# A change to a kernel

A Trainium2 kernel in Tile for eight cores. Each change is traced through the code before it is run; then its result is given, and at the end why.

## The inputs

From the reference program:

~~~python
kernel_name = 'mk_prb_d1_jaxref_r8_c2dca7'
_drawn_inputs = setup_float32
def setup_float32(seed: int=0):
    np.random.seed(seed)
    _w = jnp.asarray
    def _L0_attn_setup():
        import math
        import jax, jax.numpy as jnp
        import numpy as np
        B, S, D, H = (1, 256, 256, 16)
        HD = D // H
        SCALE = HD ** (-0.5)
        EPS = 1e-05
        def _layernorm(y, w, b):
            mu = jnp.mean(y, -1, keepdims=True)
            var = jnp.mean((y - mu) ** 2, -1, keepdims=True)
            return (y - mu) * jax.lax.rsqrt(var + EPS) * w + b
        key = jax.random.key(0)
        ks = jax.random.split(key, 8)
        std = D ** (-0.5)
        return {'x': jax.random.normal(ks[0], (B, S, D), jnp.float32), 'wq': jax.random.normal(ks[1], (D, D), jnp.float32) * std, 'wk': jax.random.normal(ks[2], (D, D), jnp.float32) * std, 'wv': jax.random.normal(ks[3], (D, D), jnp.float32) * std, 'wg': jax.random.normal(ks[4], (D, D), jnp.float32) * std, 'wo': jax.random.normal(ks[5], (D, D), jnp.float32) * std, 'ln_w': jnp.ones((D,), jnp.float32), 'ln_b': jnp.zeros((D,), jnp.float32)}
    _L0_attn_in = _L0_attn_setup()
    def _L0_ffn_setup():
        import jax, jax.numpy as jnp
        import numpy as np
        B, S, H = (1, 64, 256)
        I = 192
        E = 32
        K = 4
        SCALE = 1.8
        key = jax.random.key(0)
        ks = jax.random.split(key, 9)
        init = lambda k, shape: jax.random.normal(k, shape, jnp.float32) * (1.0 / np.sqrt(shape[-1]))
        return {'x': jax.random.normal(ks[0], (B, S, H), jnp.float32), 'router_w': init(ks[1], (E, H)), 'router_b': jnp.zeros((E,), jnp.float32), 'gate_w': init(ks[2], (E, I, H)), 'up_w': init(ks[3], (E, I, H)), 'down_w': init(ks[4], (E, H, I)), 'shared_gate_w': init(ks[5], (I, H)), 'shared_up_w': init(ks[6], (I, H)), 'shared_down_w': init(ks[7], (H, I))}
    _L0_ffn_in = _L0_ffn_setup()
    _d = {'L0_attn_x': _L0_attn_in['x'], 'L0_attn_wq': _L0_attn_in['wq'], 'L0_attn_wk': _L0_attn_in['wk'], 'L0_attn_wv': _L0_attn_in['wv'], 'L0_attn_wg': _L0_attn_in['wg'], 'L0_attn_wo': _L0_attn_in['wo'], 'L0_attn_ln_w': _L0_attn_in['ln_w'], 'L0_attn_ln_b': _L0_attn_in['ln_b'], 'L0_ffn_router_w': _L0_ffn_in['router_w'], 'L0_ffn_router_b': _L0_ffn_in['router_b'], 'L0_ffn_gate_w': _L0_ffn_in['gate_w'], 'L0_ffn_up_w': _L0_ffn_in['up_w'], 'L0_ffn_down_w': _L0_ffn_in['down_w'], 'L0_ffn_shared_gate_w': _L0_ffn_in['shared_gate_w'], 'L0_ffn_shared_up_w': _L0_ffn_in['shared_up_w'], 'L0_ffn_shared_down_w': _L0_ffn_in['shared_down_w']}
    _x0 = _d['L0_attn_x']
    _d['L0_attn_x'] = jax.random.normal(jax.random.fold_in(jax.random.key(0), 1), (2, 512, 256), dtype=_x0.dtype)
    del _x0
    return _d
def setup_float32(seed=0):
    import zlib
    import numpy as np
    out = dict(_drawn_inputs(seed))
    spreads = {'L0_attn_ln_w': (1.0, 0.2), 'L0_attn_ln_b': (0.0, 0.1), 'L0_ffn_router_b': (0.0, 0.1)}
    factors = {}
    for name, (base, spread) in spreads.items():
        noise = np.random.default_rng([zlib.crc32(name.encode()), seed]).standard_normal(out[name].shape)
        drawn = base * np.exp(spread * noise) if base else spread * noise
        out[name] = jnp.asarray(drawn.astype(out[name].dtype))
    for name, factor in factors.items():
        out[name] = (out[name] * factor).astype(out[name].dtype)
    return out
def setup_inputs():
    return {k: jnp.asarray(v).astype(jnp.bfloat16) for k, v in setup_float32(0).items()}
~~~

## The kernel

This version passes the check below.

~~~python
import math
from contextlib import ExitStack
import numpy as np
import ml_dtypes
import concourse.bass as bass
from concourse import mybir
BF = mybir.dt.bfloat16
F32 = mybir.dt.float32
I32 = mybir.dt.int32
ACT = mybir.ActivationFunctionType
ALU = mybir.AluOpType
SH = ("core_a", "core_b", "hbm")
GROUP = [list(range(8))]
NE, CAP, EPS = 32, 32, 1e-5
ENG = {getattr(mybir.EngineType, n) for n in ("PE", "Activation", "DVE", "Pool", "SP")}
def input_shard_spec():
    return {
        "L0_ffn_gate_w": (SH, None, None),
        "L0_ffn_up_w": (SH, None, None),
        "L0_ffn_down_w": (SH, None, None),
    }
def _consts():
    p = np.arange(128)
    tri = (p[:, None] < p[None, :]).astype(np.float32)
    causal = (p[:, None] <= p[None, :]).astype(np.float32)
    ident = np.eye(128, dtype=np.float32)
    iota1 = np.broadcast_to(np.arange(CAP, dtype=np.float32) - 256.0, (128, CAP))
    blk = (p[:, None] // 16 == p[None, :] // 16).astype(np.float32)
    lin = np.linspace(np.float32(math.log(1 / 32)), np.float32(math.log(1 / 64)), 16)
    gam = 1.0 - np.exp(lin.astype(np.float64))
    t = np.arange(128)
    dq = np.zeros((128, 2, 128))
    dke = np.zeros((128, 2, 128))
    dko = np.zeros((128, 2, 128))
    for m in range(2):
        h = (m * 128 + p) // 16
        g = gam[h][:, None]
        dq[:, m] = g ** t[None, :] * 0.25
        dk = g ** (-t[None, :].astype(np.float64))
        ev = (h % 2 == 0)[:, None]
        dke[:, m] = dk * ev
        dko[:, m] = dk * (~ev)
    first = np.concatenate([tri - 256.0 * ident, iota1], 1)
    dv = gam[None, :] ** (128.0 - p[:, None])
    second = np.concatenate(
        [causal, blk, dq.reshape(128, 256), dke.reshape(128, 256), dko.reshape(128, 256), dv], 1
    )
    cf = np.zeros((8, 8, 16, 16, 16))
    for r in range(8):
        for i in range(r % 4):
            for d in range(16):
                cf[r, r // 4 * 4 + i, d, :, d] = gam ** (128.0 * (r % 4 - i - 1))
    bf = ml_dtypes.bfloat16
    return first.astype(bf), second.astype(bf), cf.reshape(8, 128, 256).astype(bf)
def kernel(tc, ins, outs):
    nc = tc.nc
    c1, c2, dwn = _consts()
    consts = [nc.inline_tensor(c, name=n) for c, n in ((c1, "kc_first"), (c2, "kc_second"), (dwn, "kc_prev"))]
    with (
        tc.sbuf_pool(name="sb", bufs=1) as sb,
        tc.psum_pool(name="pp", bufs=8) as pp,
        tc.manual_schedule(engines=ENG),
        ExitStack() as stack,
    ):
        _body(tc, nc, ins, outs, consts, sb, pp, stack)
def _body(tc, nc, ins, outs, consts, sb, pp, stack):
    x = ins["L0_attn_x"].rearrange("b s d -> (b s) d")
    out = outs[0].rearrange("b s d -> (b s) d")
    c1d, c2d, dwd = consts
    def T(shape, dt=BF, name=None):
        return sb.tile(shape, dt, name=name)
    def PS(dt=F32):
        return pp.tile([128, 512 if dt == F32 else 1024], dt, name="ps", tag="ps")
    def V(out, in0, in1, op):
        return nc.vector.tensor_tensor(out=out, in0=in0, in1=in1, op=op)
    mm, tp_ = nc.tensor.matmul, nc.tensor.transpose
    xs = T([128, 8, 256], name="xs")
    xr = x.rearrange("(n p) d -> p n d", p=128)
    rw = T([NE, 256], name="rw")
    bb = T([128, NE], name="bb")
    k1 = T([128, 128 + CAP], name="k1")
    gu = T([128, 2, 2, 768], name="gu")
    dA = T([128, 1024], name="dA")
    dB = T([128, 1024], name="dB")
    wg = T([128, 2, 256], name="wg")
    wo = T([128, 2, 256], name="wo")
    wn = T([128, 3, 2, 256], name="wn")
    def ldx(eng, a):
        eng.dma_start(out=xs[:, a:a + 2, :], in_=xr[:, a:a + 2, :])
    def ldw(eng, i, n):
        eng.dma_start(out=wn[:, i], in_=ins["L0_attn_" + n].rearrange("(b p) d -> p b d", p=128))
    epst = T([128, 1], F32, name="epst")
    nc.vector.memset(epst[:], EPS)
    nones = T([128, 128], name="nones")
    nc.vector.memset(nones[:], -1.0 / 256)
    def keep_warm(n):
        fin = PS()
        for _ in range(n):
            mm(fin[:, 0:128], lhsT=nones[:], rhs=nones[:], start=True, stop=True)
    keep_warm(2)
    pid_p = nc.tensor.partition_id()
    pid_v = nc.vector.partition_id()
    wA = T([128, 2, NE], name="wA")
    wB = T([128, 2, NE], F32, name="wB")
    wC = T([128, 2, NE], name="wC")
    wD = T([128, 2, NE], name="wD")
    warm = T([128, 1], F32, name="warm")
    k2 = T([128, 1040], name="k2")
    causal, blkm = k2[:, 0:128], k2[:, 128:256]
    dq, dke, dko, dv = k2[:, 256:512], k2[:, 512:768], k2[:, 768:1024], k2[:, 1024:1040]
    cf = T([128, 256], name="cf")
    sgn = T([96, 2, 2, 256], name="sgn")
    sdn = T([128, 2, 192], name="sdn")
    lnn = T([128, 2, 2], name="lnn")
    lnf = T([128, 2, 2], F32, name="lnf")
    tri, iota1 = k1[:, 0:128], k1[:, 128:128 + CAP]
    ldx(nc.sync, 0)
    ldx(nc.scalar, 2)
    nc.scalar.activation(out=warm[:], in_=epst[:], func=ACT.Silu)
    ldx(nc.sync, 4)
    ldx(nc.gpsimd, 6)
    nc.scalar.dma_start(out=rw[:], in_=ins["L0_ffn_router_w"][:, :])
    nc.sync.dma_start(out=k1[:], in_=c1d[:, :])
    nc.sync.dma_start(out=bb[:], in_=ins["L0_ffn_router_b"][:].partition_broadcast(128))
    ldw(nc.scalar, 0, "wq")
    nc.sync.dma_start(out=sdn[:], in_=ins["L0_ffn_shared_down_w"].rearrange("(b p) i -> p b i", p=128))
    tr = nc.sync.dma_start_transpose
    tr(out=gu[:, 1], in_=ins["L0_ffn_gate_w"].rearrange("e i h -> (e i) h"))
    tr(out=gu[:, 0], in_=ins["L0_ffn_up_w"].rearrange("e i h -> (e i) h"))
    dwr = ins["L0_ffn_down_w"].rearrange("e h i -> (e h) i")
    tr(out=dA[:].unsqueeze(1), in_=dwr[:, 0:128])
    tr(out=dB[:].unsqueeze(1), in_=dwr[:, 64:192])
    tr(out=wg[:], in_=ins["L0_attn_wg"][:, :])
    tr(out=wo[:], in_=ins["L0_attn_wo"][:, :])
    for m in range(4):
        nc.sync.dma_start(out=lnn[m % 2 * 64:m % 2 * 64 + 64, 0, m // 2:m // 2 + 1], in_=ins["L0_attn_ln_w"][m * 64:(m + 1) * 64].unsqueeze(1))
    for m in range(2):
        nc.sync.dma_start(out=lnn[:, 1, m:m + 1], in_=ins["L0_attn_ln_b"][m * 128:(m + 1) * 128].unsqueeze(1))
    ones = T([128, 128], name="ones")
    nc.gpsimd.memset(ones[:], 1.0)
    ident = T([128, 128], name="ident")
    nc.gpsimd.affine_select(out=ident[:], in_=ones[:], pattern=[[-1, 128]], compare_op=ALU.is_equal, fill=0.0, base=0, channel_multiplier=1)
    ident = ident[:]
    nhalf = T([128, 4], F32, name="nhalf")
    nc.gpsimd.memset(nhalf[:], -0.5)
    ldw(nc.gpsimd, 1, "wk")
    ldw(nc.gpsimd, 2, "wv")
    nc.gpsimd.dma_start(out=sgn[:, 0], in_=ins["L0_ffn_shared_gate_w"].rearrange("(b p) d -> p b d", p=96))
    nc.gpsimd.dma_start(out=sgn[:, 1], in_=ins["L0_ffn_shared_up_w"].rearrange("(b p) d -> p b d", p=96))
    pid_g = nc.gpsimd.partition_id()
    hA = T([128, 4, 2, 128], name="hA")
    hB = T([128, 4, 2, 128], name="hB")
    nc.vector.memset(hB[0:64].rearrange("p e c s -> p (e c s)"), 0.0)
    xT = T([128, 2, 2, 512], name="xT")
    st = T([128, 8, 6], F32, name="st")
    mv = T([128, 8, 2], F32, name="mv")
    std = T([128, 8], F32, name="std")
    rstd = T([128, 8], F32, name="rstd")
    nmr = T([128, 8], F32, name="nmr")
    zs = T([128, 8, NE], F32, name="zs")
    m8 = T([128, 8, 8], F32, name="m8")
    mk = T([128, 8, NE], name="mk")
    disp = T([128, 8, 4, CAP], name="disp")
    xn = T([128, 8, 256], name="xn")
    poss = {}
    wqkv = T([128, 2, 768], name="wqkv")
    wq, wkv = wqkv[:, :, 0:256], wqkv[:, :, 256:768]
    lgs = {}
    rtb = {}
    def router_w_t0():
        rtb[1] = rt = PS(BF)
        for k in range(2):
            tp_(rt[:, k * NE:(k + 1) * NE], rw[:, k * 128:(k + 1) * 128], ident[0:NE, 0:NE])
    def router_w_t1():
        nc.vector.tensor_copy(wA[:].rearrange("p k e -> p (k e)"), rtb[1][:, 0:2 * NE])
    def router_w_b():
        wb = PS()
        for i in range(2):
            for k in range(2):
                mm(wb[:, i * NE:(i + 1) * NE], lhsT=nones[:], rhs=wA[:, k, :], start=k == 0, stop=k == 1)
        rtb[0] = wb
    def router_w_c():
        V(wB[:].rearrange("p k e -> p (k e)"), rtb[0][:, 0:2 * NE], wA[:].rearrange("p k e -> p (k e)"), ALU.add)
    def router_w_d():
        nc.scalar.copy(wC[:], wB[:])
    def router_w_e():
        V(wD[:], wB[:], wC[:], ALU.subtract)
    txs = {}
    def x_transpose(hf):
        tx = PS(BF)
        for k in range(2):
            for j in range(4):
                tp_(tx[:, (k * 4 + j) * 128:(k * 4 + j + 1) * 128], xs[:, hf * 4 + j, k * 128:(k + 1) * 128], ident)
        txs[hf] = tx
    def x_evac(hf):
        nc.scalar.copy(xT[:, hf].rearrange("p k t -> p (k t)"), txs[hf][:])
    def bn(j):
        nc.vector.bn_stats(out=st[:, j, :], in_=xs[:, j, :])
    def ag(j):
        nc.vector.bn_aggr(out=mv[:, j, :], in_=st[:, j, :])
    def rstdev(hf):
        j0 = hf * 4
        nc.vector.tensor_scalar(out=std[:, j0:j0 + 4], in0=mv[:, j0:j0 + 4, 1], scalar1=EPS, scalar2=None, op0=ALU.add)
        nc.gpsimd.tensor_tensor(out=rstd[:, j0:j0 + 4], in0=std[:, j0:j0 + 4], in1=nhalf[:], op=ALU.pow)
    def logits(hf):
        lg = PS()
        for j in range(4):
            for i, w in enumerate((wC, wD)):
                for k in range(2):
                    mm(lg[:, j * NE:(j + 1) * NE], lhsT=xT[:, hf, k, j * 128:(j + 1) * 128], rhs=w[:, k, :],
                       start=(i == 0 and k == 0), stop=(i == 1 and k == 1))
        lgs[hf] = lg
    def norm_coef(hf):
        j0 = hf * 4
        nc.vector.scalar_tensor_tensor(out=nmr[:, j0:j0 + 4], in0=mv[:, j0:j0 + 4, 0], scalar=-1.0, in1=rstd[:, j0:j0 + 4], op0=ALU.mult, op1=ALU.mult)
    def norm_act(j):
        nc.scalar.activation(out=xn[:, j, :], in_=xs[:, j, :], func=ACT.Identity, scale=rstd[:, j:j + 1], bias=nmr[:, j:j + 1])
    def norm_pool(j):
        nc.gpsimd.tensor_scalar(out=xn[:, j, :], in0=xs[:, j, :], scalar1=rstd[:, j:j + 1], scalar2=nmr[:, j:j + 1], op0=ALU.mult, op1=ALU.add)
    def zh(hf):
        return zs[:, hf * 4:hf * 4 + 4, :]
    def z_scale(hf):
        V(zh(hf), lgs[hf][:, 0:4 * NE].rearrange("p (j e) -> p j e", e=NE), rstd[:, hf * 4:hf * 4 + 4].unsqueeze(2).to_broadcast([128, 4, NE]), ALU.mult)
    def z_bias(hf):
        V(zh(hf), zh(hf), bb[:].unsqueeze(1).to_broadcast([128, 4, NE]), ALU.add)
    def z_max(hf):
        for j in range(hf * 4, hf * 4 + 4):
            nc.vector.max(out=m8[:, j, :], in_=zs[:, j, :])
    def z_mask(hf):
        V(mk[:, hf * 4:hf * 4 + 4], zh(hf), m8[:, hf * 4:hf * 4 + 4, 3:4].to_broadcast([128, 4, NE]), ALU.is_ge)
        positions(hf)
    def positions(hf):
        poss[hf] = PS()
        mm(poss[hf][:, 0:128], lhsT=tri, rhs=mk[:, hf * 4:hf * 4 + 4].rearrange("p j e -> p (j e)"), start=True, stop=True)
    def dispatch(hf, slots, c=0, n=4):
        j0 = hf * 4 + c
        p3 = poss[hf][:, 0:128].rearrange("p (j e) -> p j e", e=NE)
        V(disp[:, j0:j0 + n],
          p3[:, c:c + n, bass.ds(pid_v * 4, 4)].unsqueeze(3).to_broadcast([128, n, 4, CAP]),
          slots.unsqueeze(1).unsqueeze(1).to_broadcast([128, n, 4, CAP]), ALU.is_equal)
    xTa = T([128, 2, 128], name="xTa")
    own_x = T([128, 256], name="own_x")
    lo = T([128, NE], F32, name="lo")
    mo8 = T([128, 8], F32, name="mo8")
    pmo = T([128, NE], name="pmo")
    th = T([128, NE], F32, name="th")
    den = T([128, NE], F32, name="den")
    ex = T([128, NE], F32, name="ex")
    exm = T([128, NE], F32, name="exm")
    ssum = T([128, 1], F32, name="ssum")
    rsum = T([128, 1], F32, name="rsum")
    cmb = T([128, NE], name="cmb")
    po = T([128, 8, 8, 16], name="po")
    pw = T([128, 8, 8, 16], name="pw")
    pwT = T([128, 8, 128], name="pwT")
    def combine_a(pmp):
        nc.vector.tensor_copy(lo[:].unsqueeze(1), zs[:, bass.ds(pid_v, 1), :])
        nc.vector.tensor_copy(pmo[:], pmp[:, 0:NE])
        nc.vector.max(out=mo8[:], in_=lo[:])
        nc.vector.tensor_scalar(out=lo[:], in0=lo[:], scalar1=mo8[:, 0:1], scalar2=None, op0=ALU.subtract)
    def bc4(a, e):
        return a[:].rearrange("p (r e) -> p e r", e=4)[:, e].unsqueeze(1).unsqueeze(3).to_broadcast([128, 2, 8, 16])
    def combine_po(es, slots):
        io = slots.rearrange("p (ch a) -> p ch a", a=16).unsqueeze(2).to_broadcast([128, 2, 8, 16])
        for e in es:
            nc.vector.tensor_tensor(out=po[:, e * 2:e * 2 + 2], in0=bc4(pmo, e), in1=io, op=ALU.is_equal)
    def combine_pw(es):
        for e in es:
            nc.gpsimd.tensor_tensor(out=pw[:, e * 2:e * 2 + 2], in0=po[:, e * 2:e * 2 + 2], in1=bc4(cmb, e), op=ALU.mult)
    def combine_th():
        nc.scalar.activation(out=th[:], in_=lo[:], func=ACT.Tanh, scale=0.5)
    def combine_1():
        nc.vector.tensor_scalar(out=den[:], in0=th[:], scalar1=-1.0, scalar2=1.0, op0=ALU.mult, op1=ALU.add)
    def combine_2():
        nc.vector.reciprocal(den[:], den[:])
    def combine_3():
        nc.vector.scalar_tensor_tensor(out=ex[:], in0=th[:], scalar=1.0, in1=den[:], op0=ALU.add, op1=ALU.mult)
    def combine_4():
        nc.vector.scalar_tensor_tensor(out=exm[:], in0=pmo[:], scalar=0.0, in1=ex[:], op0=ALU.is_lt, op1=ALU.mult, accum_out=ssum[:])
    def combine_5():
        nc.vector.reciprocal(rsum[:], ssum[:])
    def combine_6():
        nc.vector.tensor_scalar(out=cmb[:], in0=exm[:], scalar1=rsum[:], scalar2=1.8, op0=ALU.mult, op1=ALU.mult)
    def combine_tp(half):
        pt = PS(BF)
        for i in range(4):
            tp_(pt[:, i * 128:(i + 1) * 128], pw[:, half * 4 + i].rearrange("p r a -> p (r a)"), ident)
        return pt
    def combine_tc(half, pt):
        nc.scalar.copy(pwT[:, half * 4:half * 4 + 4].rearrange("p b t -> p (b t)"), pt[:, 0:512])
    def combine_t(half):
        combine_tc(half, combine_tp(half))
    sgu = T([128, 2, 2, 2, 96], name="sgu")
    sd = T([96, 2, 256], name="sd")
    sA = T([96, 256], name="sA")
    hs = T([96, 256], name="hs")
    wts = {}
    def shared_w():
        wts[2] = wt = PS(BF)
        for k in range(2):
            for q in range(2):
                for i in range(2):
                    n = (k * 2 + q) * 2 + i
                    tp_(wt[:, n * 96:(n + 1) * 96], sgn[:, q, i, k * 128:(k + 1) * 128], ident[0:96, 0:96])
    def shared_w_copy():
        nc.scalar.copy(sgu[:].rearrange("p k q b i -> p (k q b i)"), wts[2][:, 0:768])
    def shared_d():
        wts[3] = wt = PS(BF)
        for i in range(2):
            for h in range(2):
                tp_(wt[0:96, (i * 2 + h) * 128:(i * 2 + h + 1) * 128], sdn[:, h, i * 96:(i + 1) * 96], ident)
    def shared_d_copy(i):
        nc.scalar.copy(sd[:, i], wts[3][0:96, i * 256:(i + 1) * 256])
    def shared_x():
        psg = PS()
        for q in range(2):
            for i in range(2):
                n = q * 2 + i
                for k in range(2):
                    mm(psg[0:96, n * 128:(n + 1) * 128], lhsT=sgu[:, k, q, i, :], rhs=xTa[:, k, :], start=k == 0, stop=k == 1)
        nc.scalar.activation(out=sA[:], in_=psg[0:96, 0:256], func=ACT.Silu)
        return psg
    def shared_h(psg):
        V(hs[:], sA[:], psg[0:96, 256:512], ALU.mult)
    ghi = T([128, 2, 4, 128], name="ghi")
    xg = T([128, 2, 4, 8, CAP], name="xg")
    def gather(hf, engines):
        for h in range(2):
            g = PS()
            for j in range(4):
                mm(g[:, j * 128:j * 128 + 128], lhsT=xn[:, hf * 4 + j, h * 128:(h + 1) * 128],
                   rhs=disp[:, hf * 4 + j].rearrange("p e c -> p (e c)"), start=True, stop=True)
            dst = xg[:, h, :, hf * 4:hf * 4 + 4, :].rearrange("p e j c -> p j e c")
            src = g[:].rearrange("p (j e c) -> p j e c", j=4, e=4)
            if engines[h] == "v":
                nc.vector.tensor_copy(dst, src)
            else:
                nc.scalar.copy(dst, src)
    qs = T([128, 256], name="qs")
    ke = T([128, 256], name="ke")
    ko = T([128, 256], name="ko")
    gT = T([128, 256], name="gT")
    kv = T([128, 512], name="kv")
    vo = kv[:, 256:512]
    kp = T([128, 256], name="kp")
    sst = T([16, 256], name="sst")
    rst = T([128, 256], name="rst")
    kk = T([128, 256], name="kk")
    au = T([128, 2, 512], name="au")
    ss = T([128, 2, 128], name="ss")
    at = T([128, 4, 4, 128], name="at")
    def att_qk():
        qk = PS()
        for q, w in enumerate((wq, wkv)):
            for m in range(2):
                for k in range(2):
                    mm(qk[:, q * 256 + m * 128:q * 256 + m * 128 + 128], lhsT=w[:, k, m * 128:(m + 1) * 128], rhs=xTa[:, k, :], start=k == 0, stop=k == 1)
        return qk
    def att_k(qk):
        nc.scalar.copy(kk[:], qk[:, 256:512])
        nc.gpsimd.tensor_tensor(out=ke[:], in0=kk[:], in1=dke, op=ALU.mult)
        nc.gpsimd.tensor_tensor(out=ko[:], in0=kk[:], in1=dko, op=ALU.mult)
    def att_qs(qk):
        V(qs[:], qk[:, 0:256], dq, ALU.mult)
    def att_g():
        pv = PS()
        for m in range(2):
            for k in range(2):
                mm(pv[:, m * 128:(m + 1) * 128], lhsT=wg[:, k, m * 128:(m + 1) * 128], rhs=xTa[:, k, :], start=k == 0, stop=k == 1)
        nc.scalar.activation(out=gT[:], in_=pv[:, 0:256], func=ACT.Silu)
    def att_kv():
        pk = PS()
        for k in range(2):
            mm(pk[:], lhsT=xTa[:, k, :], rhs=wkv[:, k, :], start=k == 0, stop=k == 1)
        nc.scalar.copy(kv[:], pk[:])
        nc.gpsimd.tensor_tensor(
            out=kp[:].rearrange("p (h d) -> p h d", d=16), in0=kv[:, 0:256].rearrange("p (h d) -> p h d", d=16),
            in1=dv.unsqueeze(2).to_broadcast([128, 16, 16]), op=ALU.mult,
        )
    def att_state_own():
        pS = PS()
        for h in range(16):
            c = slice(h * 16, h * 16 + 16)
            mm(pS[0:16, c], lhsT=kp[:, c], rhs=kv[:, 256 + h * 16:272 + h * 16], start=True, stop=True)
        nc.scalar.copy(sst[:], pS[0:16, 0:256])
        inc = cc.remote_dma_broadcast_einops(rst[:], sst[:], remote_sem=cc.sems[2], repeat="R p f -> S (R p) f")
        cc.wait_inc(cc.sems[2], inc, acquire=[rst[:]])
    def att_state():
        pS = PS()
        for m in range(2):
            c = slice(m * 128, (m + 1) * 128)
            mm(pS[:, c], lhsT=cf[:, c], rhs=rst[:, c], start=True, stop=True)
        V(ss[:], pS[:, 0:256].rearrange("p (m t) -> p m t", m=2), blkm.unsqueeze(1).to_broadcast([128, 2, 128]), ALU.mult)
    def att_score(b):
        sc = PS()
        for m in range(2):
            for par, kx in enumerate((ke, ko)):
                n = m * 2 + par
                mm(sc[:, n * 128:(n + 1) * 128], lhsT=kx[b * 32:(b + 1) * 32, m * 128:(m + 1) * 128],
                   rhs=qs[b * 32:(b + 1) * 32, m * 128:(m + 1) * 128], start=True, stop=True)
        cb = causal.unsqueeze(1).to_broadcast([128, 4, 128])
        if b < 2:
            V(at[:, b], sc[:].rearrange("p (n t) -> p n t", n=4), cb, ALU.mult)
        else:
            nc.scalar.copy(au[:, b - 2], sc[:])
            nc.gpsimd.tensor_tensor(out=at[:, b], in0=au[:, b - 2].rearrange("p (n t) -> p n t", n=4), in1=cb, op=ALU.mult)
    yst = T([128, 2, 6], F32, name="yst")
    ymv = T([128, 2], F32, name="ymv")
    yv = T([128, 1], F32, name="yv")
    yr = T([128, 1], F32, name="yr")
    yn = T([128, 256], name="yn")
    zT = T([128, 256], name="zT")
    gw = T([128, 256], name="gw")
    gb = T([128, 256], name="gb")
    def att_gate(dst, i, ms=(0, 1)):
        for m in ms:
            c = slice(m * 128, (m + 1) * 128)
            nc.vector.tensor_scalar(out=dst[:, c], in0=gT[:, c], scalar1=lnf[:, i, m:m + 1], scalar2=None, op0=ALU.mult)
    def att_out_a():
        y = PS()
        for m in range(2):
            mm(y[:, m * 128:(m + 1) * 128], lhsT=qs[:, m * 128:(m + 1) * 128], rhs=ss[:, m, :], start=True, stop=False)
            for hh in range(8):
                h = m * 8 + hh
                mm(y[:, h * 16:(h + 1) * 16], lhsT=at[:, hh // 2, m * 2 + hh % 2, :], rhs=vo[:, h * 16:(h + 1) * 16], start=False, stop=hh == 7)
        nc.vector.bn_stats(out=yst[:, 0, :], in_=y[:, 0:256])
        return y
    def att_var():
        nc.vector.bn_aggr(out=ymv[:], in_=yst[:, 0, :])
    def att_rstd():
        nc.vector.tensor_scalar(out=yv[:], in0=ymv[:, 1:2], scalar1=EPS, scalar2=None, op0=ALU.add)
        nc.gpsimd.tensor_tensor(out=yr[:], in0=yv[:], in1=nhalf[:, 0:1], op=ALU.pow)
    def att_norm(y):
        nc.vector.tensor_scalar(out=yn[:], in0=y[:, 0:256], scalar1=ymv[:, 0:1], scalar2=yr[:], op0=ALU.subtract, op1=ALU.mult)
    def att_out_b():
        ty = PS(BF)
        for m in range(2):
            tp_(ty[:, m * 128:(m + 1) * 128], yn[:, m * 128:(m + 1) * 128], ident)
        V(zT[:], ty[:, 0:256], gw[:], ALU.mult)
        V(zT[:], zT[:], gb[:], ALU.add)
    def w_transpose(k):
        wts[k] = wt = PS(BF)
        for i in range(6):
            tp_(wt[:, i * 128:(i + 1) * 128], wn[:, i // 2, i % 2, k * 128:(k + 1) * 128], ident)
    def w_copy(k):
        nc.scalar.copy(wqkv[:, k, :], wts[k][:, 0:768])
    keep_warm(12)
    x_transpose(0)
    router_w_t0()
    keep_warm(6)
    for j in (0, 1):
        bn(j)
    ag(0)
    ag(1)
    bn(2)
    bn(3)
    ag(2)
    ag(3)
    rstdev(0)
    router_w_t1()
    router_w_b()
    x_transpose(1)
    bn(4)
    router_w_c()
    x_evac(0)
    router_w_d()
    x_evac(1)
    nc.gpsimd.dma_start(out=k2[:], in_=c2d[:, :])
    bn(5)
    router_w_e()
    norm_coef(0)
    norm_pool(0)
    bn(6)
    bn(7)
    for j in (4, 5, 6, 7):
        ag(j)
    rstdev(1)
    keep_warm(4)
    norm_act(1)
    norm_act(3)
    logits(0)
    logits(1)
    w_transpose(0)
    w_copy(0)
    shared_w()
    w_transpose(1)
    shared_d()
    z_scale(0)
    z_bias(0)
    z_max(0)
    z_scale(1)
    norm_coef(1)
    norm_act(7)
    shared_w_copy()
    w_copy(1)
    z_mask(0)
    z_bias(1)
    norm_pool(2)
    norm_pool(4)
    norm_pool(5)
    norm_pool(6)
    z_max(1)
    keep_warm(8)
    dispatch(0, iota1, 0, 2)
    z_mask(1)
    dispatch(0, iota1, 2, 2)
    pmp = PS()
    mm(pmp[:, 0:NE], lhsT=tri, rhs=mk[:, bass.ds(pid_p, 1), :].rearrange("p j e -> p (j e)"), start=True, stop=True)
    for q in (1, 0):
        nc.gpsimd.tensor_copy(ghi[:, :, :, q * 64:(q + 1) * 64], gu[:, q].rearrange("p k (e i) -> p k e i", e=4)[:, :, :, 128:192])
    nc.gpsimd.dma_start(out=cf[:].unsqueeze(1), in_=dwd[bass.ds(pid_g, 1), :, :].rearrange("c p f -> p c f"))
    dispatch(1, iota1, 0, 2)
    dispatch(1, iota1, 2, 2)
    shared_d_copy(0)
    gather(0, "aa")
    tp = PS(BF)
    for k in range(2):
        tp_(tp[:, k * 128:(k + 1) * 128], xn[:, bass.ds(pid_p, 1), k * 128:(k + 1) * 128], ident)
    nc.vector.tensor_copy(xTa[:].rearrange("p k t -> p (k t)"), tp[:, 0:256])
    nc.gpsimd.tensor_copy(own_x[:].unsqueeze(1), xs[:, bass.ds(pid_g, 1), :])
    gather(1, "va")
    combine_a(pmp)
    qk = att_qk()
    att_k(qk)
    combine_th()
    recv = T([128, 8, 256], name="recv")
    og = T([128, 8, 256], name="og")
    more = [T([128, 8, 256], name=f"recv{r}") for r in range(1, 4)]
    ys = T([128, 8, 256], name="ys")
    s1 = T([128, 4, 512], name="s1")
    def gateup(e, between=()):
        rhs = [xg[:, k, e].rearrange("p j c -> p (j c)") for k in range(2)]
        pga = PS()
        pup = PS()
        for k in range(2):
            mm(pga[:, 0:256], lhsT=gu[:, 1, k, e * 192:e * 192 + 128], rhs=rhs[k], start=k == 0, stop=k == 1)
        for k in range(2):
            mm(pga[:, 256:512], lhsT=ghi[:, k, e, :], rhs=rhs[k], start=k == 0, stop=k == 1)
        for k in range(2):
            mm(pup[:, 0:256], lhsT=gu[:, 0, k, e * 192:e * 192 + 128], rhs=rhs[k], start=k == 0, stop=k == 1)
        nc.scalar.activation(out=s1[:, e, :], in_=pga[:], func=ACT.Silu)
        for f in between:
            f()
        for hx, s, pu, lo in ((hB, s1[64:128, e, 256:512], pga[0:64, 256:512], 64), (hA, s1[:, e, 0:256], pup[:, 0:256], 0)):
            V(hx[lo:128, e].rearrange("p ch (j a) -> p j ch a", a=16),
              s.rearrange("p (j ch a) -> p j ch a", ch=2, a=16),
              pu.rearrange("p (j ch a) -> p j ch a", ch=2, a=16), ALU.mult)
    def down(e):
        py = PS()
        for ch in range(2):
            o = py[:, ch * 256:(ch + 1) * 256]
            mm(o, lhsT=hA[:, e, ch, :], rhs=dA[:, e * 256:(e + 1) * 256], start=True, stop=False)
            mm(o, lhsT=hB[:, e, ch, :], rhs=dB[:, e * 256:(e + 1) * 256], start=False, stop=True)
        dst = ys[:, e * 2:e * 2 + 2, :].rearrange("p b f -> p (b f)")
        nc.scalar.copy(dst, py[:])
    def send(sem, src, dst):
        inc = cc.remote_dma_broadcast_einops(dst, src, remote_sem=sem, rearrange="R (S a) b f -> S (R a) b f")
        cc.wait_inc(sem, inc, acquire=[dst])
    cnt = T([1, 1], I32, name="cnt")
    def count():
        pc = PS()
        mm(pc[:, 0:256], lhsT=ones[:], rhs=mk[:].rearrange("p j e -> p (j e)"), start=True, stop=True)
        return pc
    def count_max(pc):
        nc.vector.reduce_max(cnt[:], pc[0:1, 0:256], axis=mybir.AxisListType.X)
    cc = stack.enter_context(tc.collective(replica_groups=GROUP, shared_outs=[recv[:], og[:], rst[:], *(m[:] for m in more)], sems=7))
    att_qs(qk)
    combine_1()
    combine_2()
    gateup(0)
    shared_d_copy(1)
    combine_po((0,), iota1)
    att_kv()
    combine_3()
    combine_4()
    gateup(1)
    down(0)
    for b in (2, 3, 0, 1):
        if b == 0:
            combine_5()
            combine_po((1, 2), iota1)
            combine_po((3,), iota1)
            combine_6()
        att_score(b)
    pc = count()
    nc.gpsimd.tensor_copy(lnf[:], lnn[:])
    gateup(2)
    att_state_own()
    down(1)
    send(cc.sems[0], ys[:, 0:4, :], recv[:, 0:4, :])
    gateup(3, (att_state,))
    combine_pw((0, 1))
    att_g()
    combine_pw((2, 3))
    down(2)
    count_max(pc)
    y = att_out_a()
    att_gate(gw, 0, (0,))
    att_var()
    att_gate(gw, 0, (1,))
    att_rstd()
    down(3)
    send(cc.sems[1], ys[:, 4:8, :], recv[:, 4:8, :])
    pt = combine_tp(0)
    nc.vector.tensor_copy(pwT[:, 0:4].rearrange("p b t -> p (b t)"), pt[:, 0:512])
    att_gate(gb, 1)
    psg = shared_x()
    combine_t(1)
    att_norm(y)
    shared_h(psg)
    ga, gc = PS(), PS()
    halves = ((ga, slice(0, 128)), (gc, slice(128, 256)))
    def add(lhsT, rhs, hv=(0, 1), start=False, stop=False):
        for i in hv:
            ps, c = halves[i]
            mm(ps[:, 0:128], lhsT=lhsT, rhs=rhs[:, c], start=start, stop=stop)
    add(ident, own_x, start=True)
    for b in range(4):
        add(pwT[:, b, :], recv[:, b, :])
    att_out_b()
    for i in range(2):
        add(hs[:, i * 128:(i + 1) * 128], sd[:, i, :])
    for b in range(4, 8):
        add(pwT[:, b, :], recv[:, b, :])
    for i in range(2):
        for m in range(2):
            add(zT[:, m * 128:(m + 1) * 128], wo[:, m, :], (i,), stop=m == 1)
    ob = T([128, 256], name="ob")
    extra = T([128, 256], F32, name="extra")
    slots = T([128, CAP], name="slots")
    nc.vector.tensor_copy(ob[:, 0:128], ga[:, 0:128])
    nc.scalar.copy(ob[:, 128:256], gc[:, 0:128])
    nc.vector.tensor_copy(extra[:, 0:128], ga[:, 0:128])
    nc.vector.tensor_copy(extra[:, 128:256], gc[:, 0:128])
    def finish(pieces):
        n = 128 // pieces
        rows = [slice(c * n, c * n + n) for c in range(pieces)]
        for q, sem in zip(rows, cc.sems[7 - pieces:]):
            inc = cc.remote_dma_broadcast_einops(og[q], ob[q], remote_sem=sem, repeat="R p f -> S p R f")
            cc.wait_inc(sem, inc, acquire=[og[q]])
        for c, q in enumerate(rows):
            (nc.scalar if c % 2 else nc.sync).dma_start(out=out.rearrange("(n p) d -> p n d", p=128)[q], in_=og[q])
    def another_round(r):
        nc.vector.tensor_scalar(out=slots[:], in0=iota1, scalar1=float(r * CAP), scalar2=None, op0=ALU.add)
        for hf in range(2):
            positions(hf)
            dispatch(hf, slots[:])
            gather(hf, "va")
        for e in range(4):
            gateup(e)
            down(e)
        send(cc.sems[2 + r], ys[:], more[r - 1][:])
        combine_po(range(4), slots[:])
        combine_pw(range(4))
        combine_t(0)
        combine_t(1)
        ps = PS()
        for b in range(8):
            mm(ps[:, 0:256], lhsT=pwT[:, b, :], rhs=more[r - 1][:, b, :], start=b == 0, stop=b == 7)
        V(extra[:], extra[:], ps[:, 0:256], ALU.add)
    many = nc.values_load(
        cnt[0:1, 0:1], engines=sorted(ENG, key=str), min_val=0, max_val=128,
        skip_runtime_bounds_check_because="a tile has 128 tokens",
    )
    with tc.If(many <= CAP) as fits:
        cc.rebase()
        finish(4)
    with fits.Else():
        cc.rebase()
        another_round(1)
        with tc.If(many > 2 * CAP):
            another_round(2)
            another_round(3)
        nc.vector.tensor_copy(ob[:], extra[:])
        finish(1)
    stack.close()
~~~

## The check

Each version is built for the chip and then run in the instruction-level simulator with its race detector on. The run must end, and the outputs must be finite and agree with the reference within bounds. A version can fail by a data race, a semaphore race, a deadlock, NaN or inf, wrong values, a read of memory that it has not written, or a refusal by the build. The simulator fills memory that was never written with NaN and refuses most reads of bytes that still belong to an earlier tile. Tile gives a tile its slot at its first write; tiles of one tag take their slots in the order in which the code first writes them, while other ready work may be reordered; a deadlock over slots is found when the kernel is built. The race detector takes semaphore waits and drains, with what follows from them, as order. Queue order serves between TensorE's matmuls and transposes, except in the row-tile case below; on another engine it does not order a compute instruction's write after an earlier compute instruction's read, whatever the distance. It also counts as data races, when nothing orders them, two engines on one PSUM bank and 32-partition quadrant, reads included; two matmuls from different row tiles of one tiling mode into one bank and quadrant; and two Pool instructions in which different Q7 cores both read or both write the same 16 partitions, the cores being counted from each operand's start partition. A wait on an engine's compute instruction covers its earlier compute instructions. Most reads of SBUF or PSUM bytes last written under another tensor's name are refused, padding included.

## Change 1, to the kernel above

~~~diff
--- before.py
+++ after.py
@@ -260,10 +260,10 @@
         nc.vector.tensor_scalar(out=lo[:], in0=lo[:], scalar1=mo8[:, 0:1], scalar2=None, op0=ALU.subtract)
     def bc4(a, e):
         return a[:].rearrange("p (r e) -> p e r", e=4)[:, e].unsqueeze(1).unsqueeze(3).to_broadcast([128, 2, 8, 16])
-    def combine_po(es, slots):
+    def combine_po(es, slots, eng=nc.vector):
         io = slots.rearrange("p (ch a) -> p ch a", a=16).unsqueeze(2).to_broadcast([128, 2, 8, 16])
         for e in es:
-            nc.vector.tensor_tensor(out=po[:, e * 2:e * 2 + 2], in0=bc4(pmo, e), in1=io, op=ALU.is_equal)
+            eng.tensor_tensor(out=po[:, e * 2:e * 2 + 2], in0=bc4(pmo, e), in1=io, op=ALU.is_equal)
     def combine_pw(es):
         for e in es:
             nc.gpsimd.tensor_tensor(out=pw[:, e * 2:e * 2 + 2], in0=po[:, e * 2:e * 2 + 2], in1=bc4(cmb, e), op=ALU.mult)
@@ -569,7 +569,7 @@
     combine_2()
     gateup(0)
     shared_d_copy(1)
-    combine_po((0,), iota1)
+    combine_po((0,), iota1, nc.gpsimd)
     att_kv()
     combine_3()
     combine_4()
@@ -578,9 +578,9 @@
     for b in (2, 3, 0, 1):
         if b == 0:
             combine_5()
-            combine_po((1, 2), iota1)
+            combine_po((1, 2), iota1, nc.gpsimd)
+            combine_6()
             combine_po((3,), iota1)
-            combine_6()
         att_score(b)
     pc = count()
     nc.gpsimd.tensor_copy(lnf[:], lnn[:])
~~~

### Trace

1. The diff, in order.
 - Hunk 1: `combine_po` gains `eng=nc.vector`; the `is_equal` into `po[:, e*2:e*2+2]` is issued by `eng`. Operands: `pmo` (bf16 SBUF), `iota1`/`slots` (bf16 SBUF), `po` (bf16 SBUF).
 - Hunk 2: `combine_po((0,), iota1, nc.gpsimd)` moves e=0 to Pool.
 - Hunk 3: e=1 and e=2 move to Pool; `combine_6()` now precedes `combine_po((3,), iota1)`, which stays on Vector.
 - No pool tag, PSUM tile, semaphore or shape is altered.

2. Is the default `eng=nc.vector` resolvable? `combine_po` is defined inside `_body`, where `nc` is a parameter, so the default is evaluated with `nc` bound. The calls in `another_round`, `combine_po(range(4), slots[:])`, keep Vector.

3. Is the operand set legal on Pool? The Trainium skill's PSUM page says GpSimd cannot touch PSUM. `pmo` is `T([128, NE])`, filled by `nc.vector.tensor_copy(pmo[:], pmp[:, 0:NE])`; the PSUM read stays on Vector. `iota1` is `k1[:, 128:160]`, SBUF. `po` is SBUF.
 Shapes: `bc4(pmo, e)` takes 32 columns as r=8, e=4, picks one e, leaving [128, 8], then broadcasts to [128, 2, 8, 16] with steps 0, 4, 1-with-zero-step. `io` is [128, 2, 16] broadcast to [128, 2, 8, 16]. Output [128, 2, 8, 16] is contiguous, 256 elements. Each operand has partition plus three free dims. `combine_pw` on Pool already takes `bc4(cmb, e)` with the same three free dims, and `po` as a three-dim operand, so the rank and zero-step form is accepted there. The remaining new thing is a zero step in the r position of `io`, an ordinary [0, 8] pair.

4. Is `is_equal` allowed on Pool for `tensor_tensor`? The kernel's Pool uses are `pow` and `mult` for `tensor_tensor`, and `is_equal` only as `affine_select`'s compare. The Trainium skill describes GPSIMD elementwise arithmetic computed in fp32 by software kernels, and does not list compare ops as refused. Whether the builder's Pool list admits `is_equal` is not printed. The dtype is bf16 on input and output, as in `combine_pw`. This question stays open; nothing printed refuses it.

5. Values: `pmo` holds tri-sums minus 256 for selected tokens, integers from -256 to -129, exact in bf16; unselected entries are 0 or above. `iota1` is -256..-225, exact. An fp32 equality yields 1.0 or 0.0 on either engine.

6. Order on the data. Writer of `pmo`: Vector in `combine_a`, before `qk = att_qk()`. Reader: Pool e=0, cross-engine, and Tile tracks the RAW and emits the wait. `k1` comes from the sync-queue DMA; Pool's first read of it requires a wait Tile also derives. `manual_schedule(engines=ENG)` fixes order; semaphores still come from dependency tracking, as the passing cross-engine chains with no explicit waits show.
 `po` e=0..2 written by Pool, then `combine_pw((0, 1))` on Pool reads `po`: same engine, and each core writes and reads its own 16 partitions, all operands starting at partition 0. Cores therefore never share partitions, and the Q7 clause does not fire. e=3: Vector write, Pool read in `combine_pw((2, 3))`, as before.

7. WAR in the fallback: `another_round(1)` writes `po` on Vector after Pool reads in `combine_pw`; that edge existed. `po` WAW now runs Pool to Vector for e=0..2, with the Pool read of the same bytes in between, tracked.

8. Does moving `combine_6` break something? It reads `exm`, `rsum`; `combine_5` precedes it on Vector, `combine_4` earlier. Between `combine_5` and `combine_6` there is no longer a Vector instruction; the Vector page warns that a [P,1] scalar read right after its writer is stale without a semaphore. `rsum` is written by `reciprocal` and read as `scalar1=rsum[:]` next. Tile tracks same-engine RAW: `combine_1`, `combine_2`, `combine_3` already chain back to back, as do `nc.vector.max(out=mo8[:]...)` and the `scalar1=mo8[:, 0:1]` read. So this closes through the derived wait.

9. Deadlock over Pool order? Pool queue: `att_k` multiplies, po e=0, `kp` multiply in `att_kv`, po 1 and 2, then `au` multiplies for b=2, 3. In code order, b=2 and b=3 `att_score` come before the po calls. po needs only `pmo` and `iota1`, both produced earlier on engines that do not wait for later Pool work. No PSUM tile is held by po, so the `ps` ring of 8 gains no holder; Pool's `kp` merely starts later. No cycle forms.

10. Shared port: Pool versus Vector contention costs time only.

11. Weighing: the riskiest access is Pool's `is_equal` `tensor_tensor`, open in step 4 by an unseen builder rule; data order closes in steps 6 and 8 by tracked dependencies. The forecast is a pass, with a build refusal as the remaining risk.

Verdict before the run: it passes the check (chance of passing: 71 in 100).

### Result

The version was refused by the build.

~~~text
AssertionError: tensor_tensor on nc.gpsimd: is_equal with in0 dt.bfloat16, in1 dt.bfloat16 and out dt.bfloat16 has no Pool-engine datapath: with a floating-point out the Pool engine runs only pow, or add, subtract and mult on floating-point inputs (neuron-cc: NCC_IBIR766 "the Pool engine only supports pow/add/subtract/mult for float TensorTensor", or NCC_IXCG966 / NCC_IXCG083 when in0 is a 32- or 64-bit integer); use nc.vector.tensor_tensor
~~~

## Trying a fix

The message refuses `is_equal` in `tensor_tensor` on `nc.gpsimd` when in0, in1 and out are all bfloat16: for a floating-point out, Pool runs only pow, or add, subtract and mult on floating-point inputs. `combine_po` now issues that compare through `eng`, and the calls for e=0, 1 and 2 pass `nc.gpsimd`; `pmo`, `iota1` and `po` are all bf16. Step 4 left exactly this rule open. The other Pool `tensor_tensor` calls use mult or pow, and `affine_select` is another instruction. A repair must form the one-hot on Pool from allowed operations. With d = `pmo` minus slot, an integer, 1e-30 to the power d*d is 1 at a match, 1e-30 one slot away and zero beyond. The calls in `another_round` stay on Vector with `is_equal`.

~~~diff
--- before.py
+++ after.py
@@ -252,4 +252,7 @@
     cmb = T([128, NE], name="cmb")
     po = T([128, 8, 8, 16], name="po")
+    pdiff = T([128, 2, 8, 16], F32, name="pdiff")
+    pbase = T([128, 2, 8, 16], F32, name="pbase")
+    nc.gpsimd.memset(pbase[:], 1e-30)
     pw = T([128, 8, 8, 16], name="pw")
     pwT = T([128, 8, 128], name="pwT")
@@ -261,8 +264,13 @@
     def bc4(a, e):
         return a[:].rearrange("p (r e) -> p e r", e=4)[:, e].unsqueeze(1).unsqueeze(3).to_broadcast([128, 2, 8, 16])
-    def combine_po(es, slots, eng=nc.vector):
+    def combine_po(es, slots, pool=False):
         io = slots.rearrange("p (ch a) -> p ch a", a=16).unsqueeze(2).to_broadcast([128, 2, 8, 16])
         for e in es:
-            eng.tensor_tensor(out=po[:, e * 2:e * 2 + 2], in0=bc4(pmo, e), in1=io, op=ALU.is_equal)
+            if pool:
+                nc.gpsimd.tensor_tensor(out=pdiff[:], in0=bc4(pmo, e), in1=io, op=ALU.subtract)
+                nc.gpsimd.tensor_tensor(out=pdiff[:], in0=pdiff[:], in1=pdiff[:], op=ALU.mult)
+                nc.gpsimd.tensor_tensor(out=po[:, e * 2:e * 2 + 2], in0=pbase[:], in1=pdiff[:], op=ALU.pow)
+            else:
+                nc.vector.tensor_tensor(out=po[:, e * 2:e * 2 + 2], in0=bc4(pmo, e), in1=io, op=ALU.is_equal)
     def combine_pw(es):
         for e in es:
@@ -570,5 +578,5 @@
     gateup(0)
     shared_d_copy(1)
-    combine_po((0,), iota1, nc.gpsimd)
+    combine_po((0,), iota1, True)
     att_kv()
     combine_3()
@@ -579,5 +587,5 @@
         if b == 0:
             combine_5()
-            combine_po((1, 2), iota1, nc.gpsimd)
+            combine_po((1, 2), iota1, True)
             combine_6()
             combine_po((3,), iota1)
~~~

Pool now issues only subtract, mult and pow on floating-point operands, all in the message's list. The differences are exact in fp32, and a neighbouring slot's 1e-30 is negligible in the combine. `pdiff` and `pbase` add 2 KiB per partition. Every operand starts at partition 0, and Tile orders the reuse of `pdiff`. The remaining risk is how pow treats large exponents, or a builder rule on its bf16 out. A pass is likely. Chance of passing: 85 in 100.

The patched version passed the check.

The run confirms that the three Pool compares can be rebuilt from subtract, mult and pow with outputs within bounds; the patched version was not run on a chip. The patch cures the fault and keeps `e` = 0, 1 and 2 on Pool. It gives up the exact one-hot next to a match, and three Pool instructions replace each compare, ordered through the shared `pdiff`. The hunks were not run alone. The try's "must" holds only if the three compares are to stay on Pool: the unchanged kernel issues them on Vector and passes.

## Why change 1 failed

The deciding rule comes from the message: a Pool `tensor_tensor` with a floating-point out has a short list of arithmetic ops, and no compare is on it. `pmo`, `iota1` and `po` are floating-point because `T(...)` defaults to `dt=BF`. Before the change `combine_po` named `nc.vector` itself, so the compare never reached Pool. The call for `e` = 0 comes first in the code and is likely the one refused; the message names no call.

On a chip. The build refuses this version, so no program exists and nothing reaches a chip.

The trace in hindsight. Step 4 reached the right line and asked the right question, then left it open with "nothing printed refuses it", and step 11 turned that into a forecast of a pass. It treated an op missing from a list of refusals as likely allowed. The printed code gave a warning: every Pool `tensor_tensor` in the passing kernel is `pow` or `mult`, while every `is_equal` or `is_ge` `tensor_tensor` goes through Vector (`V` in `z_mask` and `dispatch`, and `combine_po`). The `is_equal` in `affine_select` is another instruction and shows nothing about `tensor_tensor`.

Step 3 compared shape and rank with `combine_pw`, which cannot settle the op. Step 5's "on either engine" is false for this instruction on Pool: the build refuses it, so it yields no value there.

Step 9 first lists the Pool queue with `po` for `e` = 1 and 2 before the `au` multiplies of b = 2 and 3, which is false; its next sentence gives the code's order, in which those `po` calls come after these multiplies. Step 8 is wrong that `combine_1`, `combine_2` and `combine_3` chain back to back: the Vector multiplies of `gateup(0)` stand between `combine_2` and `combine_3`. Its other example, `mo8`, does hold. The patched version keeps `combine_6()` right behind the Pool calls and before the call for `e` = 3, and it passed, which agrees with step 8's conclusion on that swap.

To carry over. When a `tensor_tensor` is moved from Vector to Pool, check the op together with the dtypes: with a floating-point out a Pool `tensor_tensor` takes only `pow`, or add, subtract and mult on floating-point inputs, so a `tensor_tensor` compare such as `is_equal` is refused there; it can stay on Vector, or be rebuilt from those ops as here.
